# A change to a kernel

A Trainium2 kernel in raw Bass. Each change is traced through the code before it is run; then its result is given, and at the end why.

## The inputs

From the reference program:

~~~python
kernel_name = 'mk_gnn_preln_d1_gnn_r8_0cdbfd'
_drawn_inputs = setup_inputs
def setup_inputs(seed: int=0):
    np.random.seed(seed)
    _w = jnp.asarray
    def _rec_inputs():
        import jax
        import jax.numpy as jnp
        _gk = jax.random.key(seed)
        x = -0.0008691 + 1 * jax.random.normal(jax.random.fold_in(_gk, 1), (6250, 128), jnp.float32)
        _s = jax.random.randint(jax.random.fold_in(_gk, 2), (100000,), 0, 6250, jnp.int32)
        _d = jax.random.randint(jax.random.fold_in(_gk, 3), (100000,), 0, 6250, jnp.int32)
        _loop = jnp.arange(6250, dtype=jnp.int32)
        src = jnp.concatenate([_s, _d, _loop])
        dst = jnp.concatenate([_d, _s, _loop])
        _o = jnp.argsort(dst, stable=True)
        src = src[_o]
        dst = dst[_o]
        return (x, src, dst)
    x, src, dst = _rec_inputs()
    def _L0_gnn_setup():
        import jax, jax.numpy as jnp
        import numpy as np
        N_NODES = 1250
        N_EDGES = 80000
        IN_CH = 128
        OUT_CH = 128
        key = jax.random.key(seed)
        k1, k2, k3, k4 = jax.random.split(key, 4)
        x = jax.random.normal(k1, (N_NODES, IN_CH), dtype=jnp.float32)
        edge_index = jax.random.randint(k2, (2, N_EDGES), 0, N_NODES, dtype=jnp.int64)
        bound = 1.0 / np.sqrt(2 * IN_CH)
        W = jax.random.uniform(k3, (OUT_CH, 2 * IN_CH), dtype=jnp.float32, minval=-bound, maxval=bound)
        b = jax.random.uniform(k4, (OUT_CH,), dtype=jnp.float32, minval=-bound, maxval=bound)
        return {'x': x, 'W': W, 'b': b, 'edge_index': edge_index}
    _L0_gnn_all = _L0_gnn_setup()
    _L0_gnn_in = {k: v for k, v in _L0_gnn_all.items() if k in ('W', 'b')}
    del _L0_gnn_all
    return {'x': x, 'src': src, 'dst': dst, 'L0_gnn_W': _L0_gnn_in['W'], 'L0_gnn_b': _L0_gnn_in['b']}
def setup_inputs(seed=0):
    import zlib
    import numpy as np
    out = dict(_drawn_inputs(seed))
    spreads = {}
    factors = {}
    for name, (base, spread) in spreads.items():
        noise = np.random.default_rng([zlib.crc32(name.encode()), seed]).standard_normal(out[name].shape)
        drawn = base * np.exp(spread * noise) if base else spread * noise
        out[name] = jnp.asarray(drawn.astype(out[name].dtype))
    for name, factor in factors.items():
        out[name] = (out[name] * factor).astype(out[name].dtype)
    return out
~~~

## The kernel

This version passes the check below. Parts that the changes do not touch are left out, as marked.

~~~python
from contextlib import ExitStack
import concourse.bass as bass
from concourse import mybir
P = 128
F32 = mybir.dt.float32
BF16 = mybir.dt.bfloat16
I32 = mybir.dt.int32
I16 = mybir.dt.int16
U32 = mybir.dt.uint32
ALU = mybir.AluOpType
ACT = mybir.ActivationFunctionType
AX = mybir.AxisListType
EPS = 1e-5
LOW = -(2.0 ** 126)
GROUP = 4
STEPS = 8
GATHERS = 4
SLOTS = 6
FLYING = 2
KS = 64
KM = 48
SPAN = 1792
PARTS = ((0, 12, 112), (12, 49, 416))
FIRST_CAP = 160
LEFT = FIRST_CAP - PARTS[0][2]
OHS = 4
CHUNK = 481
CUT, CUT_CAP, CUT_LOW = 36, 416, 232
FINALS_FROM, FINALS_EVERY = 448, 8
UNITS = ((0, 4), (4, 7), (7, 10), (10, 13))
PAD = 8190
IS_LOSER = 8192
J_AT = 14
SHIFT_AT = 20
def stages(h):
    a, z, _ = PARTS[h]
    return ((z - a) * KS + LEFT * h - 1).bit_length()
def signed(v):
    return v - (1 << 32) if v >= 1 << 31 else v
FLAG_PIECES, WORD_PIECES = 6, 5
EARLY_TREES = 4
def tree_pieces(g):
    return [("tree", c) for c in (1.45, 0.85, 0.8, 0.5, 0.3, 0.4)[:2 if g % 2 == 0 and g < 24 else 6]]
def schedule():
    pieces = [("lists", 7.4)] + [("check", 2.0)] * 3
    for i in range(21):
        pieces += [("sort", 1.6)]
    pieces += [("tiles", 2.4)] + [("flags", 1.9)] * FLAG_PIECES + [("words", 3.9)] * WORD_PIECES
    trees = 0
    for i in range(stages(1)):
        pieces += [("move", 3.8), ("move", 2.7)]
        if i >= stages(1) - EARLY_TREES:
            pieces += tree_pieces(trees)
            trees += 1
    pieces += [("list", 4.0), ("verdict", 3.0)]
    while trees < EARLY_TREES + 2:
        pieces += tree_pieces(trees)
        trees += 1
    for t in range(49):
        pieces += [("round", 1.85)] * 4
        if trees < 25:
            pieces += tree_pieces(trees)
            trees += 1
    first, total = PARTS[0][2], PARTS[0][2] + PARTS[1][2]
    now, issue, n, landed, steps = 0.0, 0.0, 0, [], []
    done, listed = [], None
    for k, (name, cost) in enumerate(pieces):
        now += cost
        here = []
        if name == "list":
            listed = now
        while n < total and len(here) < 4:
            if n % GATHERS == 0 and len(landed) <= n:
                b = n // GATHERS
                if n == first:
                    if listed is None:
                        break
                    issue = max(issue, listed)
                issue = max(issue, done[(b - SLOTS) * GATHERS + GATHERS - 1] + 0.2 if b >= SLOTS else 0.0)
                issue += GATHERS * (1.3 if name == "round" else 1.85)
                landed += [issue + 3.0] * GATHERS
            if landed[n] > now:
                break
            now += 0.4 if here else 0.22
            done.append(now)
            here.append(n)
            n += 1
        steps.append(here)
    return [name for name, _ in pieces], steps, list(range(n, total)), first, total
def edgeconv(nc, x, src, dst, W, b, out):
# ... lines 91 to 99 left out
    WIN = SPAN + hop + 1
    chk_p = 125
    chk_w = edges // chk_p
    CT = sum(c for _, _, c in PARTS)
# ... lines 104 to 108 left out
    batches = [(a, min(a + 2, tiles)) for a in range(0, tiles, 2)]
# ... lines 110 to 112 left out
    assert D == P and tiles == 49 and rest and 0 < lastj <= CUT and lastp == P - 1
    assert chk_p * chk_w == edges and (4 * P - 1) * hop < edges and UNITS[-1][1] * CHUNK >= nodes
    near_table = nc.dram_tensor("near_table", (tiles * P, D), F32, kind="Internal").ap()
    kept = (CUT_CAP, STEPS + CT - CUT_LOW)
    running = [nc.dram_tensor(f"running_max{h}", (P * c, D), F32, kind="Internal").ap() for h, c in enumerate(kept)]
    src_pad = nc.dram_tensor("src_pad", (edges + KS,), I32, kind="Internal").ap()
    winners = nc.dram_tensor("winners", (tiles, tiles * P), BF16, kind="Internal").ap()
    turned = nc.dram_tensor("turned", (tiles * P,), F32, kind="Internal").ap()
# ... lines 121 to 126 left out
    with ExitStack() as ctx:
        def sb(name, shape, dt):
            return ctx.enter_context(nc.sbuf_tensor(name, shape, dt))
        def sem(name):
            return ctx.enter_context(nc.semaphore(name))
        near = sb("near", [P, tiles, 3, D], BF16)
        acc = sb("acc", [P, tiles * P], F32)
        base = sb("base", [P, tiles, D], F32)
        ohs = sb("ohs", [P, (OHS - 1) * tiles * P // 2], F32)
        hT = sb("hT", [P, tiles * P], F32)
        rows = sb("rows", [P, SLOTS * GATHERS, D], F32)
        maxima = sb("maxima", [P, 2, STEPS, D], F32)
        sorts_mem = sb("sorts_mem", [P, 2, KS, wide], I16)
        S0, S1 = sorts_mem[:, 0, :, :], sorts_mem[:, 1, :, :]
        k2 = sb("k2", [P, KM, wide], I16)
        M = sb("M", [P, tiles, wide], BF16)
        idx = sb("idx", [P, CT], I32)
        fresh = sb("fresh", [P, CT], F32)
        iot16 = sb("iot16", [P, KS * 37 + LEFT], I16)
        last_j = sb("last_j", [P, 1], F32)
        left_count = sb("left_count", [P, 1], F32)
        twice_mean = sb("twice_mean", [P, tiles], F32)
        var = sb("var", [P, tiles], F32)
        std = sb("std", [P, tiles], F32)
        rstd = sb("rstd", [P, tiles], F32)
        shift = sb("shift", [P, tiles], F32)
        eps = sb("eps", [P, 1], F32)
        wT = sb("wT", [P, 2, D], F32)
        bias = sb("bias", [1, GROUP * D], F32)
        ones = sb("ones", [P, P], F32)
        ident = sb("ident", [P, P], F32)
        minus = sb("minus", [P, P], BF16)
        zero_i = sb("zero_i", [1, KS], I32)
        part_i = sb("part_i", [P, 1], I32)
        tgt_i = sb("tgt_i", [P, 56], I32)
        off_i = sb("off_i", [P, tiles], I32)
        iota_f = sb("iota_f", [P, P], F32)
        part_f = sb("part_f", [P, 1], F32)
# ... lines 165 to 198 left out
        least = hT[:, 4800:6000].bitcast(BF16).rearrange("p (a k j) -> p a k j", a=4, k=KM // 4)
# ... lines 200 to 203 left out
        L = ohs[:, 2304:2304 + tiles * KS].bitcast(I32).rearrange("p (j k) -> p j k", k=KS)
# ... lines 205 to 208 left out
        picks = [ohs[:, 1536:2304], ohs[:, 2416:4832]]
        e1 = [ohs[:, 768:1152].bitcast(I16), ohs[:, 4832:6048].bitcast(I16)]
        e2 = [ohs[:, 1152:1536].bitcast(I16), ohs[:, 6048:7264].bitcast(I16)]
        rows_f = rows[:, :, :].rearrange("p t d -> p (t d)")
        words = [[rows_f[:, i * 1024:(i + 1) * 1024].bitcast(I32) for i in range(3)],
                 [acc[:, 0:2416].bitcast(I32), acc[:, 2416:4832].bitcast(I32), ohs[:, 6272:8688].bitcast(I32)]]
        M_f = M[:, :, :].rearrange("p t j -> p (t j)")
        left, left_real = M_f[:, 0:2 * LEFT].bitcast(I32), M_f[:, 2 * LEFT:4 * LEFT].bitcast(F32)
        iot_s = rows_f[:, 0:KS * 37 + LEFT].bitcast(I32)
        rowsF = hT[:, :].rearrange("p (j d) -> p j d", d=D)
        ps = ctx.enter_context(nc.psum_tensor("ps", [P, 8 * 512], F32))
        def bank(i):
            return ps[:, i * 512:(i + 1) * 512]
        def run_at(n):
            return maxima[:, n // STEPS % 2, n % STEPS, :]
        wT_ps = bank(7)[:, 0:2 * D]
        count_ps = bank(7)[:, 256:257]
        flag_ps = bank(3)[:, 0:8]
        x_pad_set = sem("x_pad_set")
        base_pad_set = sem("base_pad_set")
        chk_pad_set = sem("chk_pad_set")
        smp_in = sem("smp_in")
        x_in = [sem(f"x_in{c}") for c in range(len(chunks) + 1)]
        xs_in = sem("xs_in")
        chk_in = sem("chk_in")
        w_in = sem("w_in")
        bias_in = sem("bias_in")
        pad_in = sem("pad_in")
        zero_set = sem("zero_set")
        iota_set = sem("iota_set")
        dve_step = sem("dve_step")
        ident_set = sem("ident_set")
        w_ready = sem("w_ready")
        wT_made = sem("wT_made")
        wT_ready = sem("wT_ready")
        below_ready = sem("below_ready")
        count_made = sem("count_made")
        begin_ready = sem("begin_ready")
        win_in = sem("win_in")
        starts_ready = sem("starts_ready")
        list_in = [sem(f"list_in{h}") for h in range(2)]
        var_ready = sem("var_ready")
        std_ready = sem("std_ready")
        rstd_ready = sem("rstd_ready")
        xn_ready = sem("xn_ready")
        xT_made = sem("xT_made")
        hT_ready = sem("hT_ready")
        near_made = sem("near_made")
        near_ready = sem("near_ready")
# ... lines 258 to 285 left out
        decided = sem("decided")
        final_in = [sem(f"final_in{g}") for g in range(groups)]
        accT_made = sem("accT_made")
        joined = sem("joined")
        final_ready = sem("final_ready")
        final_added = sem("final_added")
        out_done = sem("out_done")
        turned_in = sem("turned_in")
        edges_in = sem("edges_in")
        turned_out = sem("turned_out")
        loop_turn = sem("loop_turn")
        block = ctx.enter_context(nc.Block())
        def by_dve(t):
            return t % 4 == 3
        def by_pool(g):
            return g % 2 == 0 and g < groups - 1
        def act_count(t):
            return sum(not by_dve(i) for i in range(t))
        def homes(i):
            n = i * STEPS
            return [(0, n)] * (n < CUT_CAP) + [(1, 0)] * (n == 0) + [(1, n - CUT_LOW + STEPS)] * (n >= CUT_LOW)
        def stores_until(i):
            return sum(len(homes(c)) for c in range(i % 2, i + 1, 2))
        def is_step(n):
            return n != all_steps - 1
        def gathers_of(b):
            return sum(is_step(n) for c in range(b % SLOTS, b + 1, SLOTS) for n in range(c * GATHERS, (c + 1) * GATHERS))
        @block.sync
        def _(sp):
            with nc.allow_non_contiguous_dma(reason="one edge in every hop"):
                smp_src = bass.AP(dst.tensor, dst.offset, [[4 * hop, P], [hop, 4]])
                sp.dma_start(smp_i[:, :], smp_src).then_inc(smp_in, 16)
            for c, (a, z) in enumerate(chunks):
                if c == 3:
                    sp.wait_ge(begin_ready, 1)
                sp.dma_start(x_nat[:, a:z, :], x_tiles[:, a:z, :]).then_inc(x_in[c], 16)
            sp.wait_ge(x_pad_set, 1)
            sp.dma_start(x_nat[0:rest, full, :], x[full * P:nodes, :]).then_inc(x_in[len(chunks)], 16)
            sp.wait_ge(win_in, 16)
            sp.wait_ge(chk_pad_set, 1)
            sp.dma_start(chk_i[0:chk_p, 0:chk_w], dst.rearrange("(p t) -> p t", t=chk_w)).then_inc(chk_in, 16)
            with nc.allow_non_contiguous_dma(reason="the first edge of the next row"):
                sp.dma_start(chk_i[0:chk_p - 1, chk_w:chk_w + 1],
                             bass.AP(dst.tensor, dst.offset + chk_w, [[chk_w, chk_p - 1], [1, 1]])).then_inc(chk_in, 16)
# ... lines 330 to 337 left out
            def winners_store(b):
                a, z = batches[b]
                sp.wait_ge(m_ready, b + 1)
                if b >= 4 and stored[0] < b - 3:
                    sp.wait_ge(m_out[b % 4], 16 * (b // 4))
                    stored[0] = b - 3
                with nc.allow_non_contiguous_dma(reason="49 columns of every partition"):
                    sp.dma_start(winners[a:z, :].rearrange("t (p j) -> p t j", j=tiles),
                                 M[:, a:z, 0:tiles]).then_inc(m_out[b % 4], 16)
            def load(t):
                b = t // 2
                if t >= OHS:
                    sp.wait_ge(oh_used, t - OHS + 1)
                if stored[0] <= b:
                    for c in range(stored[0], b + 1):
                        sp.wait_ge(m_out[c % 4], 16 * (c // 4 + 1))
                    stored[0] = b + 1
                sp.dma_start(oh[t % OHS], winners[t:t + 1, :].to_broadcast([P, tiles * P])).then_inc(oh_in[t % OHS], 16)
            def maxima_store(i):
                sp.wait_ge(chain, (i + 1) * STEPS - (i == all_blocks - 1))
                for h, n in homes(i):
                    sp.dma_start(running_by_part[h][:, n:n + STEPS, :],
                                 maxima[:, i % 2, :, :]).then_inc(maxima_out[i % 2], 16)
# ... lines 361 to 388 left out
            for g, (a, z) in enumerate(spans):
                if by_pool(g):
                    sp.wait_ge(final_added, g // 2 + 1)
                else:
                    sp.wait_ge(final_ready, g + 1 - min(g // 2 + 1, groups // 2))
                sp.dma_start(out_rows[0:most, a:z, :], rowsF[0:most, a:z, :]).then_inc(out_done, 16)
                sp.dma_start(out_rows[most:lastp, a:z, :], rowsF[most:lastp, a:z, :]).then_inc(out_done, 16)
                if a < lastj:
                    z = min(z, lastj)
                    sp.dma_start(out[lastp * tiles + a:lastp * tiles + z, :][None, :, :],
                                 rowsF[lastp:P, a:z, :]).then_inc(out_done, 16)
            sp.wait_ge(out_done, 16 * (2 * groups + sum(a < lastj for a, _ in spans)))
        @block.scalar
        def _(act):
# ... lines 403 to 411 left out
            def deviations(h):
                at = slice(*halves[h])
                act.wait_ge(var_ready, h + 1)
                nc.scalar.activation(std[:, at], var[:, at], ACT.Sqrt, bias=eps[:, 0:1]).then_inc(std_ready, 1)
            def normalise(g):
                act.wait_ge(rstd_ready, 1 if spans[g][1] <= halves[0][1] else 2)
                if g >= 2:
                    act.wait_ge(xT_made, g - 1)
                for j in range(*spans[g]):
                    last = nc.scalar.activation(xn[:, g % 2, j - spans[g][0], :], x_nat[:, j, :], ACT.Identity,
                                                bias=shift[:, j:j + 1], scale=rstd[:, j:j + 1])
                last.then_inc(xn_ready, 1)
            def relu(g):
                a, z = spans[g]
                act.wait_ge(xT_made, g + 1)
                nc.scalar.activation(hT[:, a * P:z * P], bank(g % 2)[:, 0:(z - a) * P], ACT.Relu).then_inc(hT_ready, 1)
            def near_copy(g):
                a, z = spans[g]
                act.wait_ge(near_made, g + 1)
                nc.scalar.copy(x_nat[:, a:z, :].rearrange("p j d -> p (j d)"),
                               bank(2 + g % 2)[:, 0:(z - a) * D]).then_inc(near_ready, 1)
# ... lines 433 to 442 left out
            def part(g, k, made, ready):
                a, z = spans[g]
                act.wait_ge(made, g + 1)
                nc.scalar.activation(near[:, a:z, k, :], bank(4 + g % 3)[:, 0:(z - a) * D].rearrange("p (j d) -> p j d", d=D),
                                     ACT.Identity, bias=row_low[:, 0:1] if k == 0 else 0.0,
                                     scale=is_row[:, 0:1]).then_inc(ready, 1)
            for g in range(groups + 2):
                if g < groups:
                    part(g, 0, whole_made, hi_ready)
                if 1 <= g <= groups:
                    part(g - 1, 1, less_hi_made, mid_ready)
                if g >= 2:
                    part(g - 2, 2, less_mid_made, low_ready)
            for g, (a, z) in enumerate(spans):
                act.wait_ge(self_made, g + 1)
                nc.scalar.copy(base[:, a:z, :], bank(g % 3)[:, 0:(z - a) * D].rearrange("p (j d) -> p j d", d=D)).then_inc(base_ready, 1)
            def distances(g):
                if g == 0:
                    act.wait_ge(k2_ready, 1)
                if g >= 2:
                    act.wait_ge(y_free, g - 1)
                a, z = batches[g]
                for t in range(a, z):
                    nc.scalar.activation(y[g % 2][:, t - a, :, :], k2[:, :, :], ACT.Abs,
                                         bias=off[:, t:t + 1]).then_inc(y_made, 1)
            def one_hot(t):
                if by_dve(t):
                    return
                act.wait_ge(oh_in[t % OHS], 16 * (t // OHS + 1))
                nc.scalar.activation(oh[t % OHS], oh[t % OHS], ACT.Abs, bias=neg_l[:, 0:1]).then_inc(oh_abs, 1)
                act.wait_ge(oh_abs, act_count(t) + 1)
                nc.scalar.activation(oh[t % OHS], oh[t % OHS], ACT.Relu, bias=1.0, scale=-1.0).then_inc(oh_ready, 1)
            for g in range(EARLY_TREES):
                distances(g)
            for t in range(tiles):
                one_hot(t)
                if t + EARLY_TREES < len(batches):
                    distances(t + EARLY_TREES)
        def edge_by_edge(pool):
            HALF = P // 2
            LOAD = 1024
            near_T = near[:, :, :, :].rearrange("p j a d -> p (j a d)").bitcast(F32)[:, 0:tiles * P]
# ... lines 485 to 516 left out
            if edges % LOAD:
                chunk(edges // LOAD * LOAD, edges % LOAD, (edges // LOAD + 1) * 32)
            pool.drain()
            nc.gpsimd.tensor_scalar(near_T, best_T[:, :], LOW / 2, None, ALU.is_gt)
            pool.drain()
            nc.gpsimd.dma_start(turned[None, :], near_T[0:1, :]).then_inc(turned_out, 16)
            pool.wait_ge(turned_out, 16)
            nc.gpsimd.tensor_tensor(best_T[:, :], best_T[:, :], near_T, ALU.mult)
            nc.gpsimd.dma_start(some, turned.rearrange("(p j) -> p j", j=tiles)).then_inc(turned_out, 16)
            pool.drain()
            pool.wait_ge(turned_out, 32)
            nc.gpsimd.memset(x_again[:, :, :], 0.0)
            pool.drain()
            nc.gpsimd.dma_start(x_again[0:most, :, :], x_rows[0:most, :, :]).then_inc(turned_out, 16)
            nc.gpsimd.dma_start(x_again[most:lastp, :, :], x_rows[most:lastp, :, :]).then_inc(turned_out, 16)
            nc.gpsimd.dma_start(x_again[lastp:P, 0:lastj, :], x[lastp * tiles:nodes, :][None, :, :]).then_inc(turned_out, 16)
            pool.wait_ge(turned_out, 80)
            by_node = some[:, :, None].to_broadcast([P, tiles, D])
            nc.gpsimd.tensor_tensor(base[:, :, :], base[:, :, :], x_again[:, :, :], ALU.subtract)
            pool.drain()
            nc.gpsimd.tensor_tensor(base[:, :, :], base[:, :, :], by_node, ALU.mult)
            pool.drain()
            nc.gpsimd.tensor_tensor(base[:, :, :], base[:, :, :], x_again[:, :, :], ALU.add)
            pool.drain()
        @block.gpsimd
        def _(pool):
            nc.gpsimd.iota(hop_i[:, :], [[tiles, P]], base=0, channel_multiplier=0).then_inc(iota_set, 1)
            nc.gpsimd.iota(part_i[:, :], [[0, 1]], base=0, channel_multiplier=1).then_inc(iota_set, 1)
            nc.gpsimd.iota(iota_i[:, :], [[1, P]], base=0, channel_multiplier=0).then_inc(iota_set, 1)
            nc.gpsimd.iota(tgt_i[:, :], [[1, 56]], base=0, channel_multiplier=tiles).then_inc(iota_set, 1)
            nc.gpsimd.iota(off_i[:, :], [[-256, tiles]], base=0, channel_multiplier=0).then_inc(iota_set, 1)
            nc.gpsimd.memset(x_nat[:, full, :], 0.0).then_inc(x_pad_set, 1)
            nc.gpsimd.iota(iot_s, [[1, KS * 37 + LEFT]], base=1, channel_multiplier=0).then_inc(iota_set, 1)
            pool.wait_ge(begin_ready, 1)
            nc.gpsimd.indirect_dma_start(win_i, None, dst[:, None],
                                         bass.IndirectOffsetOnAxis(begin_i[:, 0:1], 0)).then_inc(win_in, 16)
            pool.wait_ge(pad_in, 32)
            for h, (a, z, _) in enumerate(PARTS):
                pool.wait_ge(starts_ready, h + 1)
                for j in range(a, z):
                    nc.gpsimd.indirect_dma_start(L[:, j, :], None, src_pad[:, None],
                                                 bass.IndirectOffsetOnAxis(start_i[:, j:j + 1], 0)).then_inc(list_in[h], 16)
            def finals(g):
                a, z = spans[g]
                for j in range(a, z):
                    h = 0 if j < CUT else 1
                    nc.gpsimd.indirect_dma_start(
                        rowsF[:, j, :], None, running[h][:, :],
                        bass.IndirectOffsetOnAxis(end_row[:, j:j + 1], 0)).then_inc(final_in[g], 16)
            def stored(blocks):
                for i in (blocks - 1, blocks - 2):
                    pool.wait_ge(maxima_out[i % 2], 16 * stores_until(i))
            pool.wait_ge(near_out, 16 * groups)
            for b in range(all_steps // GATHERS):
# ... lines 571 to 583 left out
                for g in range(early_groups):
                    if (b + 1) * GATHERS == FINALS_FROM + g * FINALS_EVERY:
                        if g == 0:
                            pool.wait_ge(m_ready, len(batches))
                            stored(CUT_CAP // STEPS)
                        finals(g)
# ... lines 590 to 613 left out
            def transposes(g):
                a, z = spans[g]
                pe.wait_ge(xn_ready, g + 1)
                if g >= 2:
                    pe.wait_ge(hT_ready, g - 1)
                for i in range(z - a):
                    last = nc.tensor.transpose(bank(g % 2)[:, i * D:(i + 1) * D], xn[:, g % 2, i, :], ident[:, :])
                last.then_inc(xT_made, 1)
            def near_products(g):
                a, z = spans[g]
                pe.wait_ge(hT_ready, g + 1)
                if g >= 2:
                    pe.wait_ge(near_ready, g - 1)
                for j in range(a, z):
                    last = nc.tensor.matmul(bank(2 + g % 2)[:, (j - a) * D:(j - a + 1) * D], hT[:, j * P:(j + 1) * P],
                                            wT[:, 0, :], start=True, stop=True)
                last.then_inc(near_made, 1)
# ... lines 631 to 636 left out
            def whole(g):
                a, z = spans[g]
                if g >= 3:
                    pe.wait_ge(low_ready, g - 2)
                for j in range(a, z):
                    last = nc.tensor.matmul(bank(4 + g % 3)[:, (j - a) * D:(j - a + 1) * D], hT[:, j * P:(j + 1) * P],
                                            wT[:, 0, :], start=j == a, stop=j == z - 1)
                last.then_inc(whole_made, 1)
            def less(g, k, ready, made):
                a, z = spans[g]
                pe.wait_ge(ready, g + 1)
                nc.tensor.matmul(bank(4 + g % 3)[:, 0:(z - a) * D], minus[:, :], near[:, a:z, k, :],
                                 start=False, stop=True, skip_group_check=True).then_inc(made, 1)
# ... lines 650 to 702 left out
        def _(dve):
            own = [0]
            def then(ins):
                own[0] += 1
                ins.then_inc(dve_step, 1)
            def settled():
                dve.wait_ge(dve_step, own[0])
            V = nc.vector
            V.memset(base[96:P, lastj:tiles, :], 0.0).then_inc(base_pad_set, 1)
# ... lines 712 to 717 left out
            V.memset(zero_i[:, :], 0).then_inc(zero_set, 1)
            dve.wait_ge(iota_set, 5)
            then(V.tensor_copy(hop_f[:, :], hop_i[:, :]))
            then(V.tensor_copy(part_f[:, :], part_i[:, :]))
# ... lines 722 to 724 left out
            settled()
            V.tensor_scalar(ident[:, :], iota_f[:, :], part_f[:, 0:1], None, ALU.is_equal).then_inc(ident_set, 1)
            V.tensor_scalar(minus[:, :], iota_f[:, :], part_f[:, 0:1], -1.0, ALU.is_equal, ALU.mult).then_inc(ident_set, 1)
            dve.wait_ge(smp_in, 16)
            then(V.tensor_copy(smp[:, :], smp_i[:, :]))
            settled()
            for c in range(4):
                V.tensor_scalar(below[:, c, :], hop_f[:, :], smp[:, c:c + 1], None, ALU.is_gt).then_inc(below_ready, 1)
            then(V.tensor_scalar(past[:, :], tgt[:, :], float(nodes), float(edges), ALU.is_ge, ALU.mult))
            then(V.tensor_scalar(neg_l[:, :], part_f[:, :], -1.0, None, ALU.mult))
# ... lines 735 to 737 left out
            then(V.tensor_scalar(tgt[:, :], tgt[:, :], float(nodes - 1), None, ALU.min))
            dve.wait_ge(count_made, 1)
            then(V.tensor_scalar(begin_f[:, :], count_ps, float(hop), float(-hop), ALU.mult, ALU.add))
            settled()
            then(V.tensor_scalar(begin_f[:, :], begin_f[:, :], 0.0, float(edges - WIN), ALU.max, ALU.min))
            settled()
            V.tensor_copy(begin_i[:, :], begin_f[:, :]).then_inc(begin_ready, 1)
            dve.wait_ge(w_in, 16)
            V.tensor_tensor(w_diff[:, :], w_sb[:, 0:D], w_sb[:, D:2 * D], ALU.subtract).then_inc(w_ready, 1)
            def statistics(h):
                for j in range(*halves[h]):
                    if j % 8 == 0:
                        dve.wait_ge(x_in[j // 8], 16)
                    then(V.bn_stats(stats[:, j, :], x_nat[:, j, :]))
                settled()
# ... lines 753 to 758 left out
                settled()
                V.scalar_tensor_tensor(var[:, at], var[:, at], 1.0 / D, std[:, at], ALU.mult, ALU.add).then_inc(var_ready, 1)
            def scales(h):
                at = slice(*halves[h])
                dve.wait_ge(std_ready, h + 1)
                then(V.reciprocal(rstd[:, at], std[:, at]))
                settled()
                V.scalar_tensor_tensor(shift[:, at], twice_mean[:, at], -0.5, rstd[:, at],
                                       ALU.mult, ALU.mult).then_inc(rstd_ready, 1)
            def find(a, z):
                for c in range(a, z, 8):
                    then(V.max_index(pos[:, c:c + 8], tgt[:, c:c + 8], win))
            def begins(h):
                at = (slice(0, 16), slice(16, 56))[h]
                settled()
                then(V.tensor_copy(start[:, at], pos[:, at]))
                settled()
                then(V.scalar_tensor_tensor(start[:, at], start[:, at], begin_f[:, 0:1], past[:, at], ALU.add, ALU.max))
                settled()
                then(V.tensor_scalar(start[:, at], start[:, at], float(edges), 0.0, ALU.min, ALU.max))
                settled()
                a, z, _ = PARTS[h]
                V.tensor_copy(start_i[:, a:z], start[:, a:z]).then_inc(starts_ready, 1)
                then(V.tensor_tensor(deg[:, a:z], start[:, a + 1:z + 1], start[:, a:z], ALU.subtract))
            statistics(0)
            scales(0)
            dve.wait_ge(iota_set, 6)
            then(V.tensor_copy(iot16[:, :], iot_s))
            dve.wait_ge(win_in, 16)
            then(V.tensor_copy(win, win_i))
            settled()
# ... lines 790 to 803 left out
            def check():
                dve.wait_ge(chk_in, 32)
                then(V.tensor_copy(chk[0:chk_p, :], chk_i[0:chk_p, :]))
                yield
# ... lines 808 to 816 left out
            def columns(h):
                a, z, _ = PARTS[h]
                return a, z, (wide if z == tiles else z)
            def lists(h):
                a, z, q = columns(h)
                dve.wait_ge(list_in[h], 16 * (z - a))
                then(V.tensor_tensor(S1[:, :, a:q], iota_f[:, 0:KS, None].to_broadcast([P, KS, q - a]),
                                     deg[:, None, a:q].to_broadcast([P, KS, q - a]), ALU.is_ge))
                settled()
                then(V.scalar_tensor_tensor(S0[:, :, a:z], S1[:, :, a:z], float(PAD),
                                            L[:, a:z, :].rearrange("p j k -> p k j"), ALU.mult, ALU.max))
                settled()
            def merges():
                m = 2
                while m <= KS:
                    yield m, 0
                    d = m // 4
                    while d:
                        yield m, d
                        d //= 2
                    m *= 2
            steps_of_sort = list(merges())
            def sort_step(h, i):
# ... lines 840 to 844 left out
                if d == 0 and m > 2:
                    one = one.rearrange("p (b m) j -> p b m j", m=m)
                    two = two.rearrange("p (b m) j -> p b m j", m=m)
                    lo, hi = slice(0, m // 2), slice(m - 1, m // 2 - 1, -1)
                    then(V.tensor_tensor(two[:, :, lo, :], one[:, :, lo, :], one[:, :, hi, :], ALU.min))
                    then(V.tensor_tensor(two[:, :, hi, :], one[:, :, lo, :], one[:, :, hi, :], ALU.max))
                else:
                    d = max(d, 1)
                    one = one.rearrange("p (b m) j -> p b m j", m=2 * d)
                    two = two.rearrange("p (b m) j -> p b m j", m=2 * d)
                    then(V.tensor_tensor(two[:, :, 0:d, :], one[:, :, 0:d, :], one[:, :, d:2 * d, :], ALU.min))
                    then(V.tensor_tensor(two[:, :, d:2 * d, :], one[:, :, 0:d, :], one[:, :, d:2 * d, :], ALU.max))
            def tile_numbers():
                settled()
                tiles_of = S0[:, 0:KM, :]
                then(V.tensor_scalar(tiles_of, S1[:, 0:KM, :], 0x3f80, None, ALU.bitwise_and))
                settled()
                V.tensor_tensor(k2[:, :, :], S1[:, 0:KM, :], tiles_of, ALU.add).then_inc(k2_ready, 1)
                dve.wait_ge(k2_ready, 1)
            def loser_flags(h):
                a, z, q = columns(h)
                n = q - a
                S = S1[:, :, a:q]
                J = S0[:, :, a:q]
                eq = e1[h][:, 0:KS * n].rearrange("p (k j) -> p k j", k=KS)
                ne = e2[h][:, 0:KS * n].rearrange("p (k j) -> p k j", k=KS)
                settled()
                then(V.tensor_scalar(J, S, 7, None, ALU.logical_shift_right))
                then(V.tensor_tensor(ne[:, 1:KS, :], S[:, 1:KS, :], S[:, 0:KS - 1, :], ALU.not_equal))
                yield
                then(V.memset(ne[:, 0:1, :], 1))
                then(V.memset(eq[:, 0:1, :], 0))
                settled()
                then(V.tensor_tensor(eq[:, 1:KM, :], J[:, 1:KM, :], J[:, 0:KM - 1, :], ALU.is_equal))
                then(V.tensor_scalar(eq[:, KM:KS, :], S[:, KM:KS, :], 8000.0, None, ALU.is_lt))
                yield
                settled()
                then(V.tensor_scalar(J, S, P - 1, None, ALU.bitwise_and))
                yield
                settled()
                then(V.scalar_tensor_tensor(eq, J, float(P - 1), eq, ALU.is_equal, ALU.max))
                yield
                settled()
                real = z - a
                lin = picks[h][:, LEFT * h:LEFT * h + real * KS].rearrange("p (j k) -> p k j", k=KS)
                then(V.tensor_tensor(lin, eq[:, :, 0:real], ne[:, :, 0:real], ALU.mult))
                yield
                settled()
                yield
            def loser_words(h):
                a, z, _ = columns(h)
                n = z - a
                before = LEFT * h
                at = n * KS + before
                pick, r = picks[h][:, 0:at], prefix[h][:, 0:at]
                first = PARTS[0][2] if h else 0
                cap = CT if h else FIRST_CAP
                if h:
                    then(V.tensor_copy(pick[:, 0:before], left_real[:, :]))
                    then(V.tensor_copy(words[h][0][:, 0:before], left[:, :]))
                settled()
                then(V.tensor_tensor_scan(r, pick, pick, 0.0, ALU.add, ALU.max))
                yield
                by_j = words[h][0][:, before:at].rearrange("p (j k) -> p j k", k=KS)
                then(V.scalar_tensor_tensor(by_j, pick[:, before:at].rearrange("p (j k) -> p j k", k=KS), float(IS_LOSER),
                                            S1[:, :, a:z].rearrange("p k j -> p j k"), ALU.mult, ALU.add))
                yield
                settled()
                then(V.scalar_tensor_tensor(words[h][1][:, 0:at], r, -1.0, iot16[:, 0:at], ALU.mult, ALU.add))
                then(V.scalar_tensor_tensor(by_j, iota_f[:, a:z, None].to_broadcast([P, n, KS]), float(1 << J_AT), by_j,
                                            ALU.mult, ALU.add))
                then(V.tensor_copy(tot[:, 1:n + 1], r[:, before + KS - 1:at:KS]))
# ... lines 917 to 945 left out
            def compact(h):
                a, z, _ = columns(h)
                T = (z - a) * KS + LEFT * h
# ... lines 949 to 972 left out
            def loser_list(h):
# ... lines 974 to 977 left out
                settled()
                then(V.tensor_scalar(low, done[:, 0:cap], IS_LOSER - 1, None, ALU.bitwise_and))
                then(V.tensor_scalar(of_j, done[:, 0:cap], J_AT, 63, ALU.logical_shift_right, ALU.bitwise_and))
                settled()
                then(V.tensor_tensor(fresh[:, at + 1:at + cap], of_j[:, 1:cap], of_j[:, 0:cap - 1], ALU.not_equal))
                if h:
                    then(V.tensor_scalar(fresh[:, at:at + 1], of_j[:, 0:1], last_j[:, 0:1], None, ALU.not_equal))
                else:
                    then(V.memset(fresh[:, at:at + 1], 1.0))
                    then(V.tensor_copy(last_j[:, :], of_j[:, cap - 1:cap]))
                    then(V.tensor_scalar(left[:, :], done[:, cap:FIRST_CAP], (1 << SHIFT_AT) - 1 - IS_LOSER, None, ALU.bitwise_and))
                V.tensor_scalar(idx[:, at:at + cap], low, float(nodes - 1), None, ALU.min).then_inc(lists_ready[h], 1)
                settled()
                then(V.tensor_scalar(fresh[:, at:at + cap], fresh[:, at:at + cap], LOW, None, ALU.mult))
                if not h:
                    then(V.tensor_scalar(left_real[:, :], iota_f[:, 0:LEFT], left_count[:, 0:1], None, ALU.is_lt))
                    settled()
                    then(V.scalar_tensor_tensor(left[:, :], left_real[:, :], float(IS_LOSER), left[:, :], ALU.mult, ALU.add))
                dve.wait_ge(lists_ready[h], 1)
                settled()
            def chain_step(n):
                b, i = n // GATHERS, n // STEPS
                if n % GATHERS == 0:
                    dve.wait_ge(gathered[b % SLOTS], 16 * gathers_of(b))
                if n and is_step(n):
                    dve.wait_ge(chain, n)
                if i and n % STEPS == STEPS - 1 and n < all_steps - 1:
                    dve.wait_ge(maxima_out[(i - 1) % 2], 16 * stores_until(i - 1))
                if is_step(n):
                    V.scalar_tensor_tensor(run_at(n + 1), run_at(n), fresh[:, n:n + 1],
                                           rows[:, n % (SLOTS * GATHERS), :], ALU.add, ALU.max).then_inc(chain, 1)
            def tree(g):
                a, z = batches[g]
                n, half, mine = z - a, g % 2 * 2, y[g % 2]
                dve.wait_ge(y_made, z)
                then(V.tensor_tensor(mine[:, 0:n, 0:24, :], mine[:, 0:n, 0:24, :], mine[:, 0:n, 24:48, :], ALU.min))
                yield
                settled()
                if g >= 2:
                    dve.wait_ge(m_ready, g - g % 2)
                V.tensor_tensor(least[:, half:half + n, :, :], mine[:, 0:n, 0:12, :], mine[:, 0:n, 12:24, :],
                                ALU.min).then_inc(y_free, 1)
                yield
                if len(tree_pieces(g)) > 2:
                    a = batches[g - g % 2][0]
                    n = z - a
                    dve.wait_ge(y_free, g + 1)
                    for d in (6, 3):
                        then(V.tensor_tensor(least[:, 0:n, 0:d, :], least[:, 0:n, 0:d, :], least[:, 0:n, d:2 * d, :], ALU.min))
                        yield
                        settled()
                    then(V.tensor_tensor(least[:, 0:n, 0, :], least[:, 0:n, 0, :], least[:, 0:n, 1, :], ALU.min))
                    yield
                    settled()
                    V.scalar_tensor_tensor(M[:, a:z, :], least[:, 0:n, 0, :], float(P - 1), least[:, 0:n, 2, :],
                                           ALU.min, ALU.min).then_inc(m_ready, 1 + g % 2)
                    yield
            def verdict():
                dve.wait_ge(base_ready, groups)
                settled()
                V.memset(spare[:, 1:2], 0.0).then_inc(flags_ready, 1)
                dve.wait_ge(flags_made, 1)
                then(V.tensor_copy(flag_s[:, :], flag_ps))
                settled()
                then(V.tensor_scalar(flag_s[:, 3:4], flag_s[:, 3:4], float(nodes), None, ALU.not_equal))
                settled()
                then(V.tensor_reduce(spare[:, 0:1], flag_s[:, :], AX.X, ALU.add))
                settled()
                V.tensor_copy(disorder[:, :], spare[:, 0:1]).then_inc(disorder_ready, 1)
            def one_hot(t):
                dve.wait_ge(oh_in[t % OHS], 16 * (t // OHS + 1))
                V.tensor_scalar(oh[t % OHS], oh[t % OHS], part_f[:, 0:1], None, ALU.is_equal).then_inc(oh_equal, 1)
            def dense_round(n):
                r = n % rounds
                a, z = UNITS[r]
                into = acc[:, a * CHUNK:z * CHUNK].rearrange("p (c w) -> p c w", w=CHUNK)
                found = ps[:, 4 * (n % 2) * 512:4 * (n % 2 + 1) * 512].rearrange("p (c w) -> p c w", w=512)[:, 0:z - a, 0:CHUNK]
                dve.wait_ge(dense_made, n + 1)
                if n < rounds:
                    V.tensor_copy(into, found).then_inc(max_done, 1)
                else:
                    dve.wait_ge(max_done, n - rounds + 1)
                    V.tensor_tensor(into, found, into, ALU.max).then_inc(max_done, 1)
            lists(0)
            for i in range(len(steps_of_sort)):
                sort_step(0, i)
            for _ in loser_flags(0):
# ... lines 1065 to 1072 left out
            for k, name in enumerate(names):
# ... lines 1074 to 1084 left out
                if name == "words":
                    if wordings == 0:
                        dve.wait_ge(near_out, 16 * groups)
                    next(wording)
                    wordings += 1
# ... lines 1090 to 1112 left out
            for g, (a, z) in enumerate(spans):
                dve.wait_ge(accT_made, g + 1)
                dve.wait_ge(final_in[g], 16 * (z - a))
                found = bank(g % 4)[:, 0:(z - a) * D].rearrange("p (j d) -> p j d", d=D)
                V.tensor_tensor(rowsF[:, a:z, :], found, rowsF[:, a:z, :], ALU.max).then_inc(joined, 1)
                if not by_pool(g):
                    dve.wait_ge(joined, g + 1)
                    V.tensor_tensor(rowsF[:, a:z, :], rowsF[:, a:z, :], base[:, a:z, :], ALU.add).then_inc(final_ready, 1)
def kernel(**inputs):
# ... lines 1122 to 1126 left out
    for name in ["x", "src", "dst", "L0_gnn_W", "L0_gnn_b"]:
        a = np.ascontiguousarray(inputs[name])
        arrays[f"in_{name}"] = a
        args.append(nc.dram_tensor(f"in_{name}", a.shape, mybir.dt.from_np(a.dtype), kind="ExternalInput").ap())
    args.append(nc.dram_tensor("out_x", inputs["x"].shape, F32, kind="ExternalOutput").ap())
# ... lines 1132 to 1134 left out
~~~

## The check

Each version is built for the chip and then run in the instruction-level simulator with its race detector on. The run must end, and the outputs must be finite and agree with the reference within bounds. A version can fail by a data race, a semaphore race, a deadlock, NaN or inf, wrong values, a read of memory that it has not written, or a refusal by the build. The simulator fills memory that was never written with NaN and refuses most reads of bytes that still belong to an earlier tile.

## Change 1, to the kernel above

~~~diff
--- before.py
+++ after.py
@@ -1,3 +1,4 @@
+import math
 from contextlib import ExitStack
 import concourse.bass as bass
 from concourse import mybir
@@ -39,8 +40,27 @@
     return v - (1 << 32) if v >= 1 << 31 else v
 FLAG_PIECES, WORD_PIECES = 6, 5
 EARLY_TREES = 4
+def window(g):
+    per_tile, before, upto = 33.0 / 49, g // 2 * 4, min(g // 2 * 4 + 3, 48)
+    low, high = per_tile * before, per_tile * upto
+    first = max(0, math.floor(low - 2.75 * math.sqrt(low)))
+    count = max(8, -(-(math.ceil(high + 2.75 * math.sqrt(high) + 1) - first) // 4) * 4)
+    first = min(first, KM - count)
+    return first, first + count
+def last_halvings(g):
+    first, end = window(g)
+    n, left = (end - first) // 4, []
+    while n > 2:
+        n -= n // 2
+        left.append(n)
+    return left
 def tree_pieces(g):
-    return [("tree", c) for c in (1.45, 0.85, 0.8, 0.5, 0.3, 0.4)[:2 if g % 2 == 0 and g < 24 else 6]]
+    first, end = window(g)
+    half = (end - first) // 2 * 100
+    costs = [0.17 + half * 0.00052, 0.17 + half * 0.00026]
+    if g % 2 or g == 24:
+        costs += [0.17 + n * 200 * 0.00052 for n in last_halvings(g)] + [0.4]
+    return [("tree", c) for c in costs]
 def schedule():
     pieces = [("lists", 7.4)] + [("check", 2.0)] * 3
     for i in range(21):
@@ -143,6 +163,8 @@
         idx = sb("idx", [P, CT], I32)
         fresh = sb("fresh", [P, CT], F32)
         iot16 = sb("iot16", [P, KS * 37 + LEFT], I16)
+        under = sb("under", [P, KM], I16)
+        over = sb("over", [P, KM], I16)
         last_j = sb("last_j", [P, 1], F32)
         left_count = sb("left_count", [P, 1], F32)
         twice_mean = sb("twice_mean", [P, tiles], F32)
@@ -236,6 +258,7 @@
         pad_in = sem("pad_in")
         zero_set = sem("zero_set")
         iota_set = sem("iota_set")
+        limits_set = sem("limits_set")
         dve_step = sem("dve_step")
         ident_set = sem("ident_set")
         w_ready = sem("w_ready")
@@ -301,6 +324,9 @@
             return g % 2 == 0 and g < groups - 1
         def act_count(t):
             return sum(not by_dve(i) for i in range(t))
+        opens = [window(g)[0] for g in range(0, 25, 2)]
+        closes = [window(g)[1] for g in range(0, 25, 2)]
+        assert opens == sorted(opens) and closes == sorted(closes) and opens[0] == 0 and closes[-1] == KM
         def homes(i):
             n = i * STEPS
             return [(0, n)] * (n < CUT_CAP) + [(1, 0)] * (n == 0) + [(1, n - CUT_LOW + STEPS)] * (n >= CUT_LOW)
@@ -462,8 +488,9 @@
                 if g >= 2:
                     act.wait_ge(y_free, g - 1)
                 a, z = batches[g]
+                first, end = window(g)
                 for t in range(a, z):
-                    nc.scalar.activation(y[g % 2][:, t - a, :, :], k2[:, :, :], ACT.Abs,
+                    nc.scalar.activation(y[g % 2][:, t - a, 0:end - first, :], k2[:, first:end, :], ACT.Abs,
                                          bias=off[:, t:t + 1]).then_inc(y_made, 1)
             def one_hot(t):
                 if by_dve(t):
@@ -547,6 +574,14 @@
             nc.gpsimd.iota(off_i[:, :], [[-256, tiles]], base=0, channel_multiplier=0).then_inc(iota_set, 1)
             nc.gpsimd.memset(x_nat[:, full, :], 0.0).then_inc(x_pad_set, 1)
             nc.gpsimd.iota(iot_s, [[1, KS * 37 + LEFT]], base=1, channel_multiplier=0).then_inc(iota_set, 1)
+            for q in range(1, len(closes)):
+                if closes[q] > closes[q - 1]:
+                    nc.gpsimd.memset(under[:, closes[q - 1]:closes[q]], 4 * sum(c <= closes[q - 1] for c in closes) - 1)
+            for q in range(1, len(opens)):
+                if opens[q] > opens[q - 1]:
+                    nc.gpsimd.memset(over[:, opens[q - 1]:opens[q]], 4 * sum(c <= opens[q - 1] for c in opens) - 1)
+            pool.drain()
+            pool.sem_inc(limits_set, 1)
             pool.wait_ge(begin_ready, 1)
             nc.gpsimd.indirect_dma_start(win_i, None, dst[:, None],
                                          bass.IndirectOffsetOnAxis(begin_i[:, 0:1], 0)).then_inc(win_in, 16)
@@ -875,10 +910,22 @@
                 then(V.memset(ne[:, 0:1, :], 1))
                 then(V.memset(eq[:, 0:1, :], 0))
                 settled()
-                then(V.tensor_tensor(eq[:, 1:KM, :], J[:, 1:KM, :], J[:, 0:KM - 1, :], ALU.is_equal))
+                if h == 0:
+                    dve.wait_ge(limits_set, 1)
+                u, o = closes[0], opens[-1]
+                at = PARTS[0][2] * h
+                far = fresh[:, at:at + o * n // 2].bitcast(I16).rearrange("p (k j) -> p k j", k=o)
+                then(V.tensor_tensor(eq[:, 1:u, :], J[:, 1:u, :], J[:, 0:u - 1, :], ALU.is_equal))
+                then(V.tensor_tensor(eq[:, u:KM, :], J[:, u - 1:KM - 1, :], under[:, u:KM, None].to_broadcast([P, KM - u, n]),
+                                     ALU.max))
                 then(V.tensor_scalar(eq[:, KM:KS, :], S[:, KM:KS, :], 8000.0, None, ALU.is_lt))
-                yield
-                settled()
+                then(V.tensor_tensor(far, J[:, 0:o, :], over[:, 0:o, None].to_broadcast([P, o, n]), ALU.is_gt))
+                yield
+                settled()
+                then(V.tensor_tensor(eq[:, u:KM, :], J[:, u:KM, :], eq[:, u:KM, :], ALU.is_le))
+                then(V.scalar_tensor_tensor(far, S[:, 0:o, :], 8000.0, far, ALU.is_lt, ALU.mult))
+                settled()
+                then(V.tensor_tensor(eq[:, 0:o, :], eq[:, 0:o, :], far, ALU.max))
                 then(V.tensor_scalar(J, S, P - 1, None, ALU.bitwise_and))
                 yield
                 settled()
@@ -1008,28 +1055,30 @@
                                            rows[:, n % (SLOTS * GATHERS), :], ALU.add, ALU.max).then_inc(chain, 1)
             def tree(g):
                 a, z = batches[g]
-                n, half, mine = z - a, g % 2 * 2, y[g % 2]
+                n, at, mine = z - a, g % 2 * 2, y[g % 2]
+                half = (window(g)[1] - window(g)[0]) // 2
+                quarter = half // 2
                 dve.wait_ge(y_made, z)
-                then(V.tensor_tensor(mine[:, 0:n, 0:24, :], mine[:, 0:n, 0:24, :], mine[:, 0:n, 24:48, :], ALU.min))
+                then(V.tensor_tensor(mine[:, 0:n, 0:half, :], mine[:, 0:n, 0:half, :], mine[:, 0:n, half:2 * half, :], ALU.min))
                 yield
                 settled()
                 if g >= 2:
                     dve.wait_ge(m_ready, g - g % 2)
-                V.tensor_tensor(least[:, half:half + n, :, :], mine[:, 0:n, 0:12, :], mine[:, 0:n, 12:24, :],
+                V.tensor_tensor(least[:, at:at + n, 0:quarter, :], mine[:, 0:n, 0:quarter, :], mine[:, 0:n, quarter:half, :],
                                 ALU.min).then_inc(y_free, 1)
                 yield
-                if len(tree_pieces(g)) > 2:
+                if g % 2 or g == len(batches) - 1:
                     a = batches[g - g % 2][0]
-                    n = z - a
+                    n, places = z - a, quarter
                     dve.wait_ge(y_free, g + 1)
-                    for d in (6, 3):
-                        then(V.tensor_tensor(least[:, 0:n, 0:d, :], least[:, 0:n, 0:d, :], least[:, 0:n, d:2 * d, :], ALU.min))
+                    for left in last_halvings(g):
+                        gone = places - left
+                        then(V.tensor_tensor(least[:, 0:n, 0:gone, :], least[:, 0:n, 0:gone, :], least[:, 0:n, left:places, :],
+                                             ALU.min))
+                        places = left
                         yield
                         settled()
-                    then(V.tensor_tensor(least[:, 0:n, 0, :], least[:, 0:n, 0, :], least[:, 0:n, 1, :], ALU.min))
-                    yield
-                    settled()
-                    V.scalar_tensor_tensor(M[:, a:z, :], least[:, 0:n, 0, :], float(P - 1), least[:, 0:n, 2, :],
+                    V.scalar_tensor_tensor(M[:, a:z, :], least[:, 0:n, 0, :], float(P - 1), least[:, 0:n, 1, :],
                                            ALU.min, ALU.min).then_inc(m_ready, 1 + g % 2)
                     yield
             def verdict():
~~~

### Trace

1. The hunks in order:
- `import math`.
- `window(g)`, `last_halvings(g)` and a new `tree_pieces(g)`, which also feeds `schedule()`.
- SBUF tensors `under` and `over`, [P, 48] I16 each.
- Semaphore `limits_set`.
- Lists `opens` and `closes`, with an assert.
- ACT `distances` writes `y[..., 0:end - first, :]` from `k2[:, first:end, :]`.
- Pool memsets of `under`/`over`, `pool.drain()`, `pool.sem_inc(limits_set, 1)`.
- `loser_flags`: new limits, with `far` laid over `fresh`.
- `tree`: variable halvings over `y` and `least`, ending in M.

2. Windows by hand, with per_tile = 0.6735.
- Pair 0: high 2.02, ceil(2.02+3.91+1)=7, count 8, giving 0..8.
- Pair 1: 0..12. Pair 2: 0..16. Pair 3: 0..20.
- Pair 4: low 10.78, first 1, upper 24, count 24, giving 1..25.
- Pair 5: 3..31. Pair 6: 5..33. Pair 7: 6..38. Pair 8: 8..40. Pair 9: 10..42.
- Pair 10: first 12, upper 45, count 36, giving 12..48.
- Pair 11: first 14 is pulled back to 12, giving 12..48.
- Pair 12 (upto 48): first 16 is pulled back to 12, giving 12..48.

Both lists are sorted, `opens[0]` is 0 and `closes[-1]` is 48. The assert holds.

3. Do the new halvings cover every place? The counts give quarters 2, 3, 4, 5, 6, 7, 7, 8, 8, 8, 9, 9, 9.
- Quarter 2: `last_halvings` is empty, and the final instruction reads places 0 and 1.
- Quarter 3: left 2, gone 1, so place 0 takes place 2.
- Quarter 9: left 5 (0:4 with 5:9), then 3 (0:2 with 3:5), then 2 (0:1 with 2:3). Every place is folded.

In the first halvings, count 12 folds 0:6 with 6:12 and then 0:3 with 3:6. Writes never overlap the second input. The largest quarter, 9, fits `least`'s 12. Both batches of a pair share g//2 and so share a quarter, and no place of `least` that this pair did not write is read.

4. Does the empty halving list lose a wait? `dve.wait_ge(y_free, g + 1)` still precedes the final read, and y_free counts exactly the instructions that wrote `least`. For g=1 it waits for 2. Other cases have `settled()` after each halving. For reuse, `dve.wait_ge(m_ready, g - g % 2)` remains: at g=2 it needs 2, which g=1's increment of 2 supplies, and g=24 brings the total to 25. The loop variable `left` is local to `tree`, so `loser_list` keeps its own buffer.

5. Do the piece count and the generator agree? g=0: two costs, two yields. g=1: two plus zero plus one, three yields. g=23: two plus three plus one, six yields. g=24 matches the same formula with `g == 24`. The driver's lines 1074-1084 are left out, but the printed producers agree.

6. Could shorter costs make the static order circular? Pool stops at `m_ready` = 25 only when (b+1)*4 = 448. Chain steps from 112 begin after "list"; six trees are placed before the rounds, and the other 19 in the first 19 tiles. At 7.4 plus about 2 each that is some 180 microseconds. At 5.2 per four steps, roughly 140 chain steps fall there, reaching about 250, well below 448. Each piece also asks only for steps the model says have landed. ACT's `distances(4)` follows `one_hot(0)`, whose winners need only trees 0 and 1. No cycle appears.

7. ACT and DVE on y. ACT waits `y_free >= g - 1` before reusing a slot, and DVE waits `y_made >= z`, where each tile increments once. The write covers end-first places and the tree reads 2*half, the same number since the counts are multiples of four. `k2` holds 48 places, so 12:48 is inside.

8. `under`: places 8..11 get 3, 12..15 get 7, 16..19 get 11, 20..24 get 15, and so on; 42..47 get 39. All of 8..47 are written. A tile up to 3 at place 8 is outside pair 0's window, as intended. `over`: place 0 gets 4*4-1=15, places 1..2 get 19, and 10..11 get 39. All of 0..11 are written. A tile of 16 or more at place 0 precedes opening 1 of pair 4, as intended.

9. Who orders those memsets with the DVE reads? They carry no semaphore of their own. `pool.drain()` stands between them and the increment. The Trainium skill's PSUM page warns that a sequencer increment alone is no completion signal, and says a drain waits until the engine is idle. Here the drain comes first and the increment is behind it, so `dve.wait_ge(limits_set, 1)` before the first h=0 use covers all writes. The increment happens once and nothing else uses the semaphore. No wait by Pool on DVE precedes it, so no deadlock forms.

10. Values in `loser_flags`. For places 8..47, eq = J[k] <= max(J[k-1], under[k]). J is sorted, so the first part is equality. PAD has tile 63: the first pad is not flagged, later pads are flagged but `ne` is 0. For places below 12, `far` is J > over, multiplied by S < 8000, which removes pads. A duplicate across a window edge keeps one copy: its first copy is either inside the window or flagged. A later same-tile entry that becomes the minimum is also a loser, and a repeated maximum is harmless. Coverage is complete.

11. Hazards there. u=8 and o=12 overlap in 8..11. The `is_le` and `far` instructions are followed by `settled()` before eq[0:12] is updated. `J` is overwritten by `S & 127` only after that same `settled()`, so its readers have finished. `eq` is read next after another `settled()`.

12. Is `far` safe in `fresh`? For h=0, n=12 gives 72 words, 0:72, and `loser_list(0)` writes those later behind `settled()` calls. For h=1, q-a=38, as e1's 2432 elements show, giving 228 words, 112:340, within 528. Interleaved chain steps read only columns below 112 until "list". `loser_list(1)` rewrites from 112 afterwards. Every word of `far` is written before it is read.

13. More losers: does the list overflow? The mean is near 449 per partition with deviation about 24, so a maximum near 515; tails of 2.75 deviations add a few, under 528. The first twelve nodes average about 112 against 160, and the first 36 stay below 416. The margin is thinner but positive. How overflow is tested lies partly in left-out lines.

14. Legality and space. The new operands in `loser_flags` are I16 in SBUF starting at partition 0, with legal unit steps and broadcasts. Pool touches no PSUM. Printed tensors total about 209100 bytes against about 212,800; the two new ones add 192. Some allocations may be in left-out lines 165-198, so the total cannot be formed.

15. The riskiest new access is DVE's read of `under`/`over`, closed by the drain before `sem_inc` and by `dve.wait_ge(limits_set, 1)`. The reuse of `fresh` is closed by its offset of 112. List capacity and unseen space are the remaining doubts. The forecast is a pass.

Verdict before the run: it passes the check (chance of passing: 82 in 100).

### Result

The version passed the check. It also gave the right result on a Trainium2 chip.

## Why change 1 passed

A near version failed with a data race:

~~~text
RaceCondition: Single-core race (core 0)
WRITE(hT) without proper synchronization with prior op READ(hT) which is PE instruction #88, but this WRITE is only synchronized with PE instructions through #38.
Prior Instruction I-3444 :  PE Matmult out=[dt.float32@ps_set+1664:[[4096, 128], [1, 128]]] in=[dt.float32@wT_set:[[256, 128], [1, 128]], dt.float32@hT_set+4736:[[6272, 128], [1, 128]]] start_tensor_calc=True stop_tensor_calc=True tile_size=(128, 128) tile_position=(0, 0) 
[cut]
~~~

From that version to this one:

~~~diff
--- before.py
+++ after.py
@@ -914,18 +914,17 @@
                     dve.wait_ge(limits_set, 1)
                 u, o = closes[0], opens[-1]
-                far = least[:, :, :, :].rearrange("p a k j -> p (a k j)").bitcast(I16)[:, 0:2 * o * n].rearrange(
-                    "p (a k j) -> p a k j", a=2, k=o)
+                at = PARTS[0][2] * h
+                far = fresh[:, at:at + o * n // 2].bitcast(I16).rearrange("p (k j) -> p k j", k=o)
                 then(V.tensor_tensor(eq[:, 1:u, :], J[:, 1:u, :], J[:, 0:u - 1, :], ALU.is_equal))
                 then(V.tensor_tensor(eq[:, u:KM, :], J[:, u - 1:KM - 1, :], under[:, u:KM, None].to_broadcast([P, KM - u, n]),
                                      ALU.max))
                 then(V.tensor_scalar(eq[:, KM:KS, :], S[:, KM:KS, :], 8000.0, None, ALU.is_lt))
-                then(V.tensor_tensor(far[:, 0, :, :], J[:, 0:o, :], over[:, 0:o, None].to_broadcast([P, o, n]), ALU.is_gt))
-                then(V.tensor_scalar(far[:, 1, :, :], S[:, 0:o, :], 8000.0, None, ALU.is_lt))
+                then(V.tensor_tensor(far, J[:, 0:o, :], over[:, 0:o, None].to_broadcast([P, o, n]), ALU.is_gt))
                 yield
                 settled()
                 then(V.tensor_tensor(eq[:, u:KM, :], J[:, u:KM, :], eq[:, u:KM, :], ALU.is_le))
-                then(V.tensor_tensor(far[:, 0, :, :], far[:, 0, :, :], far[:, 1, :, :], ALU.mult))
-                settled()
-                then(V.tensor_tensor(eq[:, 0:o, :], eq[:, 0:o, :], far[:, 0, :, :], ALU.max))
+                then(V.scalar_tensor_tensor(far, S[:, 0:o, :], 8000.0, far, ALU.is_lt, ALU.mult))
+                settled()
+                then(V.tensor_tensor(eq[:, 0:o, :], eq[:, 0:o, :], far, ALU.max))
                 then(V.tensor_scalar(J, S, P - 1, None, ALU.bitwise_and))
                 yield
~~~

The easiest place to break was the scratch array `far` in `loser_flags`. The passing version lays it over `fresh[:, at:at + o * n // 2]`: words 0:72 for h=0, and 112:340 for h=1. DVE writes both before `loser_list` refills those columns with real values. The chain steps interleaved with the second part's flags read only columns below 112 until "list", so they miss its `far`.

The near version laid `far` over `least`, which is `hT[:, 4800:6000]`. The message names a PE Matmult reading `hT_set+4736`, 128 columns wide, so it overlaps from 4800. Its output at ps+1664, start and stop both true and `wT` at offset 0 match `near_products(9)`, tile 37. DVE was synchronised with PE only through #38, and the read was #88. The WRITE is likely the first `is_gt` or `is_lt` into `far`; the message does not print it. The printed flags code has no wait on PE. The first printed wait on `near_out` in the driver comes only at "words", after the flags.

The rule is in the message: a write must be ordered after the prior read. Moving `far` to `fresh` removes the need for that order. `least` in `tree` stands in both versions; there DVE first waits on `y_made`, which ACT raises only after its earlier work, such as `part` waiting on PE's `whole_made`.

The trace in hindsight. The forecast was right. Step 12 decided it: it placed `far` in `fresh` at 0:72 and 112:340, kept it off the columns the chain steps read, and found every word written before its read. Step 9 closed the new cross-engine read with the drain and `limits_set`. Recounted, the windows, quarters, limit values and the 209104 printed bytes agree; Step 13's mean and deviation were estimates, and the space in step 14 rested on left-out allocations. The pass settles that the kernel fits and that the tested inputs give right outputs. It does not show how close the lists came to overflow.

To carry over. When a change puts new scratch over an existing buffer, list every engine that still reads the underlying tensor under any name at that point in the program, and find the wait that covers the last of those reads.
